# A change to a kernel

A Trainium2 kernel in raw Bass. Each change is traced through the code before it is run; then its result is given, and at the end why.

## The inputs

The reference program's inputs, by name, type and shape:

~~~text
x: float32 [6250, 256]
src: int32 [100000]
dst: int32 [100000]
edge_type_8: int32 [100000]
L0_gnn_W1: float32 [256, 128]
L0_gnn_b1: float32 [128]
L0_gnn_W2: float32 [128, 256]
L0_gnn_b2: float32 [256]
L0_ffn_router_w: float32 [8, 256]
L0_ffn_w1: float32 [8, 256, 256]
L0_ffn_b1: float32 [8, 256]
L0_ffn_w2: float32 [8, 256, 256]
L0_ffn_b2: float32 [8, 256]
L1_gnn_W: float32 [8, 256, 256]
L1_gnn_attn_src: float32 [8, 32]
L1_gnn_attn_dst: float32 [8, 32]
L1_ffn_Wr: float32 [256, 8]
L1_ffn_br: float32 [8]
L1_ffn_W1: float32 [8, 256, 512]
L1_ffn_b1: float32 [8, 512]
L1_ffn_W2: float32 [8, 512, 256]
L1_ffn_b2: float32 [8, 256]
L1_ffn_gamma: float32 [256]
L1_ffn_beta: float32 [256]
~~~

## The kernel

This version passes the check below. Parts that the changes do not touch are left out, as marked.

~~~python
from contextlib import ExitStack
import concourse.bass as bass
from concourse import mybir
ALU = mybir.AluOpType
ACT = mybir.ActivationFunctionType
F32 = mybir.dt.float32
BF16 = mybir.dt.bfloat16
I32 = mybir.dt.int32
AX = mybir.AxisListType.X
P = 128
NODES = 6250
D = 256
KD = D // P
HID = 128
# ... lines 15 to 20 left out
NT = -(-NODES // P)
NPAD = NT * P
ET = -(-EDGES // P)
STEPS = -(-(ET + NT - 1) // 16) * 16
ETP = ET + 2
SCH = -(-(STEPS + 8) // P)
PSTEPS = SCH * P
TURNS = STEPS // 16
HALVES = ETP // 8
HALF_RING = 9
RING = 8 * HALF_RING
GROUP = 8
PAD_DST = 1 << 20
ROW = D + HEADS
GT = 7
NG = NT // GT
GH = GT * P // 2
HW = HD + 1
SBS = 16
NSB = STEPS // SBS
RB = 3
# ... lines 42 to 47 left out
class Count:
    def __init__(self, ctx, nc, name):
        self.sem = ctx.enter_context(nc.semaphore(name))
        self.base = 0
    def lift(self, engine):
        engine.sem_inc(self.sem, 1)
        self.base = 1
    def after(self, n):
        self.base += n
class Tally:
    def __init__(self, engine, counts, start=0):
        self.engine, self.sem, self.start, self.base, self.n = engine, counts.sem, start, counts.base, 0
    def up(self):
        self.n += 1
        return 1
    def value(self):
        return self.base + self.start + self.n
def load_registers(engine, name, row, start, count, top=None):
    regs = [engine.alloc_register(f"{name}_{engine.engine.name}_{q}") for q in range(count)]
    engine.load(regs, row[0:1, bass.ds(start, count)])
    return regs if top is None else [engine.snap(r, min_val=0, max_val=top) for r in regs]
def first_two(c, prob, iota8m, one1, one2, top1, top2, idx1, idx2, tmp, n):
    v = c.engine
    shape = [prob.shape[0], n, 8]
    def wide(x):
        return x.unsqueeze(2).to_broadcast(shape)
    def pick(src, top, idx, one):
        v.tensor_reduce(top, src, AX, ALU.max).then_inc(c.sem, c.up())
        v.wait_ge(c.sem, c.value())
        v.tensor_tensor(tmp, src, wide(top), ALU.is_equal).then_inc(c.sem, c.up())
# ... lines 78 to 82 left out
        v.tensor_tensor(one, iota8m, wide(idx), ALU.is_equal).then_inc(c.sem, c.up())
# ... lines 84 to 88 left out
def gnn_ffn_kernel(nc, x, src, dst, typ, src_e, dst_first, dst_firsts, g_w1, g_b1, g_w2, g_b2, m_rw, m_w1, m_b1,
# ... lines 90 to 92 left out
    def sb(name, shape, dt=F32, where=ctx):
        return where.enter_context(nc.sbuf_tensor(name, shape, dt))
    def sig(name):
        return Count(ctx, nc, name)
    with ctx:
        t_gcn = [nc.dram_tensor(f"t_gcn{k}", (NPAD, HID), F32, kind="Internal").ap() for k in range(2)]
        t_msg = nc.dram_tensor("t_msg", (NPAD * TYPES, ROW), F32, kind="Internal").ap()
        t_same = nc.dram_tensor("t_same", (PSTEPS, LINK), F32, kind="Internal").ap()
        t_same8 = nc.dram_tensor("t_same8", (PSTEPS // SBS, SBS, HEADS, LINK), F32, kind="Internal").ap()
        t_near = nc.dram_tensor("t_near", (PSTEPS // SBS, SBS * P), BF16, kind="Internal").ap()
# ... lines 103 to 111 left out
        idx3 = sb("idx3", [P, PSTEPS], I32)
        dloc = sb("dloc", [P, PSTEPS])
        typf = sb("typf", [P, PSTEPS])
        joined = sb("joined", [1, PSTEPS])
        through = sb("through", [1, PSTEPS])
        onward = sb("onward", [1, PSTEPS])
        nrow = sb("nrow", [1, PSTEPS], I32)
        past = sb("past", [1, PSTEPS], I32)
# ... lines 120 to 124 left out
        dinv = sb("dinv", [P, NT])
# ... lines 126 to 129 left out
        stage = sb("stage", [P, 32], I32)
# ... lines 131 to 133 left out
        s_out = sig("s_out")
# ... lines 135 to 138 left out
        s_row = [sig(f"s_row{j}") for j in range(RB * SBS)]
        s_stage = sig("s_stage")
        s_used = sig("s_used")
        s_hot = sig("s_hot")
        s_added = sig("s_added")
        s_ld = [sig(f"s_ld{j}") for j in range(4)]
        s_same = sig("s_same")
        s_a, s_b, s_c, s_d, s_e, s_f = (sig(f"s_{k}") for k in "abcdef")
        with nc.Block() as b:
            @b.vector
            def _(v):
                for s in (s_pool, s_dve, s_act, s_pe, s_stage, s_used, s_hot, s_added, s_a, s_b, s_c, s_d, s_e, s_f):
                    s.lift(v)
        gcn_rows = ctx.enter_context(ExitStack())
# ... lines 153 to 158 stand in the diff
        firsts_i = sb("firsts_i", [P, -(-ETP // P)], I32, gcn_rows)
        def row_statistics(v):
            with v.Fori(0, NG) as i:
                for j in range(GT):
                    v.bn_stats(bn6[:, i * GT + j, :], xs[:, i * GT + j, :])
        with ExitStack() as ph:
            iota_i = sb("iota_i", [P, P], I32, ph)
            pcol_i = sb("pcol_i", [P, 1], I32, ph)
            step_i = sb("step_i", [P, SCH], I32, ph)
            tile_i = sb("tile_i", [1, ETP], I32, ph)
            pcol = sb("pcol", [P, 1], F32, ph)
            stepf = sb("stepf", [P, SCH], F32, ph)
            krow = sb("krow", [1, ETP], F32, ph)
            first_i = sb("first_i", [1, ETP], I32, ph)
            kall = sb("kall", [P, ETP], F32, ph)
            kcmp = sb("kcmp", [P, SCH, ETP], F32, ph)
            tf = sb("tf", [P, SCH], F32, ph)
            ti = sb("ti", [P, SCH], I32, ph)
            nf = sb("nf", [P, SCH], F32, ph)
            n128 = sb("n128", [P, SCH], F32, ph)
            raw = [[sb(f"raw{k}_{c}", [P, P], I32, ph) for c in range(SCH)] for k in range(3)]
# ... lines 180 to 183 left out
            with nc.Block() as b:
                @b.sync
                def _(sp):
# ... lines 187 to 195 left out
                    sp.dma_start(b1[:], g_b1.to_broadcast([P, HID])).then_inc(s_in.sem, 16)
                    sp.dma_start(b2[:], g_b2.to_broadcast([P, D])).then_inc(s_in.sem, 16)
                    sp.wait_ge(s_ld[1].sem, s_ld[1].base + 16 * NG)
                    sp.wait_ge(s_in.sem, s_in.base + 80)
                    sp.wait_ge(s_d.sem, s_d.base + SCH)
# ... lines 201 to 204 left out
                def _(g):
                    g.iota(iota_i[:], [[1, P]], base=0, channel_multiplier=0).then_inc(s_pool.sem, 1)
                    g.iota(pcol_i[:], [[0, 1]], base=0, channel_multiplier=1).then_inc(s_pool.sem, 1)
                    g.iota(step_i[:], [[P, SCH]], base=0, channel_multiplier=1).then_inc(s_pool.sem, 1)
                    g.iota(tile_i[:], [[1, ETP]], base=0, channel_multiplier=0).then_inc(s_pool.sem, 1)
                    g.wait_ge(s_c.sem, s_c.base + 4)
                    for c in range(SCH):
                        for k, a in enumerate((dst, src, typ)):
                            g.indirect_dma_start(out=raw[k][c][:], out_offset=None, in_=a,
                                                 in_offset=bass.IndirectOffsetOnAxis(ap=ti[:, c:c + 1], axis=0)
                                                 ).then_inc(s_row[c].sem, 16)
                @b.vector
                def _(v):
# ... lines 218 to 222 left out
                    v.tensor_copy(krow[:], tile_i[:]).then_inc(c.sem, c.up())
                    v.memset(ones[:], 1.0).then_inc(c.sem, c.up())
                    v.memset(same[:, :, 0:1], 1.0).then_inc(s_c.sem, 1)
                    v.memset(same[:, :, P:LINK], 1.0).then_inc(s_c.sem, 1)
                    v.wait_ge(s_ld[2].sem, s_ld[2].base + 16)
                    v.tensor_scalar(first_i[:], first_i[:], 7, None, ALU.arith_shift_right).then_inc(c.sem, c.up())
# ... lines 229 to 231 left out
                    v.tensor_scalar(minus_p[:], pcol[:], -1.0, -1.0, ALU.mult, ALU.add).then_inc(s_c.sem, 1)
                    v.tensor_scalar(first_i[:], first_i[:], float(NT - 1), None, ALU.min).then_inc(c.sem, c.up())
                    v.wait_ge(c.sem, c.value())
                    v.tensor_tensor(krow[:], krow[:], first_i[:], ALU.add).then_inc(c.sem, c.up())
# ... lines 236 to 238 left out
                    v.tensor_copy(kall[:, 392:ETP], ps[1][:, 0:ETP - 392]).then_inc(c.sem, c.up())
# ... lines 240 to 243 left out
                    v.tensor_reduce(tf[:], kcmp[:, :, 1:ETP], AX, ALU.add).then_inc(c.sem, c.up())
# ... lines 245 to 248 left out
                    v.tensor_scalar(n128[:], nf[:], -float(P), None, ALU.mult).then_inc(s_c.sem, 1)
                    v.wait_ge(s_c.sem, s_c.base + 4)
                    v.wait_ge(s_ld[1].sem, s_ld[1].base + 16 * NG)
                    row_statistics(v)
                    for k in range(SCH):
                        v.wait_ge(s_row[k].sem, s_row[k].base + 48)
# ... lines 255 to 259 left out
                        v.tensor_copy(q[2], r[2]).then_inc(c.sem, c.up())
                        v.wait_ge(c.sem, c.value())
                        v.tensor_scalar(q[4], q[0], 0.0, None, ALU.is_ge).then_inc(c.sem, c.up())
                        v.wait_ge(c.sem, c.value())
                        v.scalar_tensor_tensor(q[4], q[0], float(P - 1), q[4], ALU.is_le, ALU.mult).then_inc(c.sem, c.up())
                        v.wait_ge(c.sem, c.value())
                        v.scalar_tensor_tensor(q[5], q[1], 1.0, q[4], ALU.add, ALU.mult).then_inc(c.sem, c.up())
                        v.wait_ge(c.sem, c.value())
                        v.scalar_tensor_tensor(near[:, k, :], q[0], 1.0, q[4], ALU.add, ALU.mult).then_inc(c.sem, c.up())
                        v.tensor_tensor(same[:, k, 1:P], q[5][:, 1:P], q[5][:, 0:P - 1], ALU.is_equal).then_inc(c.sem, c.up())
                        v.scalar_tensor_tensor(q[3], r[1], float(TYPES), r[2], ALU.mult, ALU.add).then_inc(c.sem, c.up())
# ... lines 271 to 279 stand in the diff
                    v.wait_ge(c.sem, c.value())
                    v.scalar_tensor_tensor(slot[:], past[:], -float(RING), slot[:], ALU.mult, ALU.add).then_inc(c.sem, c.up())
                    v.wait_ge(c.sem, c.value())
                    v.tensor_tensor(past[:].rearrange("p (q s) -> p q s", s=GROUP), by_group,
                                    by_group[:, :, 0:1].to_broadcast([1, PSTEPS // GROUP, GROUP]), ALU.subtract).then_inc(c.sem, c.up())
                    v.wait_ge(c.sem, c.value())
                    vector_steps.append(c.n)
                @b.tensor
                def _(t):
                    t.wait_ge(s_dve.sem, s_dve.base + 10)
                    t.matmul(ps[0][:, 0:392], ones[0:1, :], krow[0:1, 0:392], start=True, stop=True)
                    t.matmul(ps[1][:, 0:ETP - 392], ones[0:1, :], krow[0:1, 392:ETP], start=True, stop=True).then_inc(s_pe.sem, 1)
                    for k in range(SCH):
                        t.wait_ge(s_d.sem, s_d.base + k + 1)
# ... lines 294 to 302 left out
                def _(a):
                    for k in range(SCH):
                        a.wait_ge(s_pe.sem, s_pe.base + k + 2)
                        w = slice(k * P, (k + 1) * P)
                        for m, o in enumerate((dloc, typf)):
                            a.copy(o[:, w], ps[2][:, m * P:(m + 1) * P]).then_inc(s_e.sem, 1)
                        for m, o in enumerate((onward, through)):
                            a.copy(o[:, w], ps[2][0:1, (m + 2) * P:(m + 3) * P]).then_inc(s_e.sem, 1)
                        a.copy(slot[:, w], ps[3][0:1, 2 * P:3 * P]).then_inc(s_e.sem, 1)
                        a.copy(idx3[:, w], ps[3][:, 0:P]).then_inc(s_e.sem, 1)
                        a.copy(nrow[:, w], ps[3][0:1, P:2 * P]).then_inc(s_e.sem, 1)
                        a.wait_ge(s_e.sem, s_e.base + 7 * (k + 1))
                        a.sem_inc(s_act.sem, 1)
# ... lines 316 to 321 left out
            s_c.after(4)
            s_d.after(SCH)
# ... lines 324 to 327 left out
            for k in range(SCH):
                s_row[k].after(48)
        def finish_statistics():
            with nc.Block() as b:
# ... lines 332 to 351 left out
                def _(a):
                    a.wait_ge(s_dve.sem, s_dve.base + 7)
                    a.activation(rstd[:], rstd[:], ACT.Sqrt).then_inc(s_act.sem, 1)
            s_dve.after(8)
            s_act.after(1)
        def build_hot(v, buf, start, ramp, n=8):
            return v.tensor_tensor(buf, dloc[:, bass.ds(start, n)].unsqueeze(2).to_broadcast([P, n, P]),
                                   ramp.unsqueeze(1).to_broadcast([P, n, P]), ALU.is_equal)
        with ExitStack() as ph:
            acc = big[:, 0:NT * HID].rearrange("p (n f) -> p n f", f=HID)
            wide_acc = big[:, 0:(NT + GROUP - 1) * HID].rearrange("p (n f) -> p n f", f=HID)
            hot_at = (NT + GROUP - 1) * HID
            hot = [big[:, hot_at + k * 8 * P:hot_at + (k + 1) * 8 * P].rearrange("p (s e) -> p s e", e=P) for k in range(2)]
            finish_statistics()
            with ExitStack() as dg:
                GW = GT * P
                FT = -(-ETP // P)
# ... lines 369 to 371 left out
                nodes_i = sb("nodes_i", [P, GW], I32, dg)
                nodes = sb("nodes", [P, GW], F32, dg)
                nid_i = sb("nid_i", [P, NT], I32, dg)
# ... lines 375 to 383 left out
                with nc.Block() as b:
                    @b.gpsimd
                    def _(g):
                        g.iota(nodes_i[:], [[1, GW]], base=0, channel_multiplier=0).then_inc(s_pool.sem, 1)
                        g.iota(nid_i[:], [[P, NT]], base=0, channel_multiplier=1).then_inc(s_pool.sem, 1)
                        for n in range(NT):
                            if n % GT == 0:
                                g.wait_ge(s_d.sem, s_d.base + 2 * (n // GT) + 2)
                            g.indirect_dma_start(out=rows[:, n, :], out_offset=None, in_=dst,
                                                 in_offset=bass.IndirectOffsetOnAxis(ap=tile_of[:, n:n + 1], axis=0)
                                                 ).then_inc(s_row[n // LATE].sem, 16)
                    @b.vector
                    def _(v):
                        def begin(g, k):
                            v.wait_ge(s_c.sem, s_c.base + g - 1)
                            v.wait_ge(s_stage.sem, s_stage.base + g + 1)
                            for f in range(FT):
                                v.tensor_scalar(began[k][:, f * GW:(f + 1) * GW], nodes[:], first[:, f:f + 1], None,
                                                ALU.is_ge).then_inc(s_a.sem, 1)
                            v.wait_ge(s_a.sem, s_a.base + g * FT + FT)
                            v.tensor_scalar(first[:], first[:], -float(GW), None, ALU.add).then_inc(s_stage.sem, 1)
                        def count(g, k):
                            v.wait_ge(s_c.sem, s_c.base + g + 1)
                            v.tensor_scalar(below[:, 0, bass.ds(g * GT + 1, GT)], ps[k][:, 0:GT], -1.0, 0.0,
                                            ALU.add, ALU.max).then_inc(s_d.sem, 1)
                            v.wait_ge(s_d.sem, s_d.base + g * 2 + 1)
                            v.tensor_copy(tile_of[:, bass.ds(g * GT, GT)], below[:, 0, bass.ds(g * GT + 1, GT)]).then_inc(s_d.sem, 1)
# ... lines 411 to 433 left out
                        for k, (lo, hi) in enumerate(((0, LATE), (LATE, NT))):
                            v.wait_ge(s_row[k].sem, s_row[k].base + 16 * (hi - lo))
# ... lines 436 to 442 left out
                        v.wait_ge(s_added.sem, s_added.base + 1)
# ... lines 444 to 452 left out
                    def _(t):
                        def tiles_begun(g, k):
                            t.wait_ge(s_a.sem, s_a.base + g * FT + FT)
                            t.wait_ge(s_d.sem, s_d.base + g * 2 - 2)
# ... lines 457 to 460 left out
                            m.then_inc(s_c.sem, 1)
# ... lines 462 to 466 left out
                        t.wait_ge(s_d.sem, s_d.base + 2 * NG)
                        with t.Fori(0, NG) as i:
                            def turn(j):
                                t.wait_ge(s_dve.sem, s_dve.base + i * GT + j + 1)
                                t.wait_ge(s_b.sem, s_b.base + i * GT + max(j - 2, 0))
# ... lines 472 to 474 left out
                            def project(j):
                                t.wait_ge(s_b.sem, s_b.base + i * GT + j + 1)
                                t.wait_ge(s_e.sem, s_e.base + i * GT + max(j - 3, 0))
                                for k in range(KD):
                                    m = t.matmul(ps[4 + j % 4][:, 0:HID], xnt[j % 4][:, k * P:(k + 1) * P], w1[:, k, :],
# ... lines 480 to 489 left out
                        m.then_inc(s_added.sem, 1)
                    @b.scalar
                    def _(a):
                        with a.Fori(0, NG) as i:
                            for j in range(GT + 2):
                                if j < GT:
                                    a.wait_ge(s_pe.sem, s_pe.base + i * GT + j + 1)
                                    a.wait_ge(s_f.sem, s_f.base + i * GT + max(j - 3, 0))
                                    a.copy(xnt[j % 4][:], ps[1 + j % 3][:, 0:D]).then_inc(s_b.sem, 1)
                                if j >= 2:
                                    a.wait_ge(s_f.sem, s_f.base + i * GT + j - 1)
                                    a.copy(acc[:, i * GT + j - 2, :], ps[4 + (j - 2) % 4][:, 0:HID]).then_inc(s_e.sem, 1)
                s_pool.after(2)
                s_a.after(FT * NG)
                s_stage.after(1 + NG)
                s_c.after(NG)
                s_d.after(2 * NG)
                s_hot.after(vector_steps[1])
                s_added.after(1)
                s_row[0].after(16 * LATE)
                s_row[1].after(16 * GT)
                for s in (s_b, s_e, s_f, s_pe, s_dve):
                    s.after(NT)
                with nc.Block() as b:
                    @b.scalar
                    def _(a):
                        a.activation(deg[:], deg[:], ACT.Sqrt).then_inc(s_act.sem, 1)
                    @b.vector
                    def _(v):
                        c = Tally(v, s_dve)
                        v.wait_ge(s_act.sem, s_act.base + 1)
                        v.tensor_tensor(ps[7][:, 0:P], iota[:], iota[:], ALU.max).then_inc(c.sem, c.up())
                        v.reciprocal(dinv[:], deg[:]).then_inc(c.sem, c.up())
                        v.wait_ge(c.sem, c.value())
                        for g in range(NG):
                            n = slice(g * GT, (g + 1) * GT)
                            v.tensor_tensor(acc[:, n, :], acc[:, n, :], dinv[:, n].unsqueeze(2).to_broadcast([P, GT, HID]), ALU.mult).then_inc(s_a.sem, 1)
                    @b.sync
                    def _(sp):
                        rows_of = t_gcn[0].rearrange("(n p) f -> p n f", p=P)
                        for g in range(NG):
                            n = slice(g * GT, (g + 1) * GT)
                            sp.wait_ge(s_a.sem, s_a.base + g + 1)
                            sp.dma_start(rows_of[:, n, :], acc[:, n, :]).then_inc(s_out.sem, 16)
                        sp.wait_ge(s_out.sem, s_out.base + 16 * NG)
                s_act.after(1)
                s_dve.after(2)
                s_a.after(NG)
                s_out.after(16 * NG)
            for conv in range(2):
                with nc.Block() as b, ExitStack() as cv:
                    ring = sb(f"ring{conv}", [P, RING, HID], F32, cv)
                    def sums(q):
                        bank = 2 * (q % 2)
# ... lines 544 to 578 stand in the diff
                            m.then_inc(s_used.sem, 8)
                    @b.vector
                    def _(v):
                        first_of = v.alloc_register(f"first{conv}")
                        build_hot(v, hot[0][:], 0, ps[7][:, 0:P]).then_inc(s_hot.sem, 1)
                        for q in range(2 * TURNS):
                            if q + 1 < 2 * TURNS:
                                if q:
                                    v.wait_ge(s_used.sem, s_used.base + q * 8)
                                build_hot(v, hot[1 - q % 2][:], q * 8 + 8, ps[7][:, 0:P]).then_inc(s_hot.sem, 1)
                            if conv == 0 and q == 2:
                                v.tensor_tensor(xs[:], xs[:], b2[:].unsqueeze(1).to_broadcast([P, NT, D]), ALU.add).then_inc(s_dve.sem, 1)
                                v.wait_ge(s_dve.sem, s_dve.base + 1)
                            v.load([first_of], nrow[0:1, q * 8:q * 8 + 1])
                            nodes_at = wide_acc[:, bass.ds(v.snap(first_of, min_val=0, max_val=NT - 1), GROUP), :]
                            v.wait_ge(s_used.sem, s_used.base + q * 8 + 8)
# ... lines 595 to 600 stand in the diff
                s_used.after(STEPS)
                s_added.after(2 * TURNS)
# ... lines 603 to 639 stand in the diff
            share = sb("m_share", [P, 2, NT], F32, mo)
            wt = big[:, 0:KD * TYPES * D].rearrange("p (k c) -> p k c", k=KD)
            b1r = big[:, NT * ROW - 2 * EXPERTS * D:NT * ROW - EXPERTS * D].rearrange("p (e f) -> p e f", e=EXPERTS)
            b2r = big[:, NT * ROW - EXPERTS * D:NT * ROW].rearrange("p (e f) -> p e f", e=EXPERTS)
            wa = sb("a_wa", [P, KD, 2 * TYPES * HEADS], F32, mo)
            with ExitStack() as ex:
                w1 = sb("m_w1s", [P, EXPERTS, KD, D], F32, ex)
                w2 = sb("m_w2s", [P, EXPERTS, KD, D], F32, ex)
                where = sb("m_where", [1, 2, SLOTS], I32, ex)
                choice = sb("m_choice", [P, 2, NT], F32, ex)
                addrf = sb("m_addrf", [P, 2, NT], F32, ex)
                shift = sb("m_shift", [P, EXPERTS], F32, ex)
                with ExitStack() as ph:
# ... lines 653 to 660 left out
                    xa = [sb(f"m_xa{k}", [P, HID], F32, ph) for k in range(4)]
# ... lines 662 to 670 left out
                    end = sb("m_end", [P, EXPERTS], I32, ph)
                    tiles_i = sb("m_tilesi", [P, EXPERTS], I32, ph)
                    tiles_f = sb("m_tilesf", [P, EXPERTS], F32, ph)
                    ends = sb("m_ends", [P, EXPERTS], F32, ph)
                    nth_i = sb("m_nthi", [1, SLOTS], I32, ph)
# ... lines 676 to 686 left out
                    with nc.Block() as b:
                        @b.sync
                        def _(sp):
                            sp.dma_start(rw[:], m_rw.rearrange("(k p) e -> p k e", p=P)).then_inc(s_in.sem, 16)
                            sp.dma_start(b1c[:], m_b1.rearrange("p e k -> p (e k)")).then_inc(s_in.sem, 16)
                            sp.dma_start(w1[:], m_w1.rearrange("e (k p) f -> p e k f", p=P)).then_inc(s_out.sem, 16)
                            sp.dma_start(w2[:], m_w2.rearrange("e (k p) f -> p e k f", p=P)).then_inc(s_out.sem, 16)
                            sp.dma_start(b2r.rearrange("p e f -> p (e f)"),
                                         m_b2.rearrange("e f -> (e f)").unsqueeze(0).to_broadcast([P, EXPERTS * D])).then_inc(s_out.sem, 16)
                            sp.wait_ge(s_const.sem, s_const.base + 8)
                            sp.dma_start(t_b1.rearrange("a (q p) -> (a q) p", p=P), b1t[:]).then_inc(s_out.sem, 16)
                            sp.dma_start(t_tok[S0 * P:(S0 + 1) * P, :], zero[:]).then_inc(s_out.sem, 16)
                            sp.wait_ge(s_out.sem, s_out.base + 16 * 5)
                            sp.dma_start(b1r.rearrange("p e f -> p (e f)"), t_b1.to_broadcast([P, EXPERTS * D])).then_inc(s_out.sem, 16)
                            for g in range(NG):
                                for j in range(2 * GT):
                                    k = g % 2 * 2 * GT + j
                                    sp.wait_ge(s_row[k].sem, s_row[k].base + g // 2 * 16 + 16)
                                sp.sem_inc(s_sent.sem, 1)
                            for e in range(EXPERTS):
                                sp.wait_ge(s_row[4 * GT + e].sem, s_row[4 * GT + e].base + 16)
                            sp.wait_ge(s_out.sem, s_out.base + 16 * 6)
                        @b.gpsimd
                        def _(g_):
                            g_.iota(nth_i[:], [[1, SLOTS]], base=0, channel_multiplier=0).then_inc(s_nth.sem, 1)
                            g_.wait_ge(s_nth.sem, s_nth.base + 1)
                            for g in range(NG):
                                g_.wait_ge(s_addr.sem, s_addr.base + g + 1)
                                for j in range(GT):
                                    n = g * GT + j
                                    for k in range(2):
                                        q = g % 2 * 2 * GT + 2 * j + k
                                        g_.indirect_dma_start(out=t_tok, out_offset=bass.IndirectOffsetOnAxis(ap=addr[:, k, n:n + 1], axis=0),
                                                              in_=xn[g % 2][:, j, :], in_offset=None).then_inc(s_row[q].sem, 16)
                            g_.wait_ge(s_end.sem, s_end.base + 1)
                            for e in range(EXPERTS):
                                g_.indirect_dma_start(out=t_tok, out_offset=bass.IndirectOffsetOnAxis(ap=end[:, e:e + 1], axis=0),
                                                      in_=zero[:], in_offset=None).then_inc(s_row[4 * GT + e].sem, 16)
                        @b.scalar
                        def _(a):
                            def scaled(n):
                                if n >= 4:
                                    a.wait_ge(s_turned.sem, s_turned.base + n - 3)
                                a.activation(xa[n % 4][:], acc[:, n, :], ACT.Copy, scale=dinv[:, n:n + 1]).then_inc(s_scaled.sem, 1)
# ... lines 731 to 811 left out
                        def _(v):
# ... lines 813 to 864 left out
                            def route(g):
                                w = slice(g * GT, (g + 1) * GT)
                                wide = [P, GT, EXPERTS]
# ... lines 868 to 872 left out
                                v.tensor_tensor(prob[:], raw_, top1[:].unsqueeze(2).to_broadcast(wide), ALU.subtract).then_inc(s_took.sem, 1)
# ... lines 874 to 878 left out
                                v.tensor_tensor(prob[:], prob[:], total[:].unsqueeze(2).to_broadcast(wide), ALU.mult).then_inc(c.sem, c.up())
# ... lines 880 to 896 left out
                                v.tensor_tensor(rank[:], ps[7][:, 0:GT * EXPERTS].rearrange("p (e j) -> p j e", e=EXPERTS),
                                                start_of[:].unsqueeze(1).to_broadcast(wide), ALU.add).then_inc(c.sem, c.up())
# ... lines 899 to 922 left out
                            v.tensor_scalar(tiles_i[:], tiles_i[:], 7, None, ALU.arith_shift_right).then_inc(c.sem, c.up())
# ... lines 924 to 938 left out
                            v.tensor_tensor(full[:], full[:], ends[0:1, :].unsqueeze(1).to_broadcast(all_slots), ALU.mult).then_inc(c.sem, c.up())
# ... lines 940 to 961 left out
                with ExitStack() as ph:
# ... lines 963 to 982 left out
                    with nc.Block() as b:
                        @b.sync
                        def _(sp):
                            from_of = [sp.alloc_register(f"m_from{j}") for j in range(8)]
                            wide = a_wt.rearrange("(k p) r o -> p k (r o)", p=P)
                            for i in range(SLOTS + STORE):
                                if i < SLOTS:
# ... lines 990 to 992 left out
                                    sp.dma_start(xin[i % XB][:], tok_tiles[sp.snap(from_of[i % 8], min_val=0, max_val=S0)]).then_inc(s_xin[i % XB].sem, 16)
                                if i == XB:
                                    for m, a in enumerate((a_src, a_dst)):
                                        sp.dma_start(attn[:, m, :], a.rearrange("h d o -> (h d o)").unsqueeze(0).to_broadcast([P, D])).then_inc(s_in.sem, 16)
                                if XB < i <= XB + PIECES:
                                    k, q = divmod(i - XB - 1, PIECES // KD)
                                    sp.dma_start(wt[:, k, q * PIECE:(q + 1) * PIECE], wide[:, k, q * PIECE:(q + 1) * PIECE]).then_inc(s_in.sem, 16)
# ... lines 1000 to 1016 left out
                            def up(i):
                                batch(t, up_of, 1, i)
                                t.wait_ge(s_flat.sem, s_flat.base + i + 1)
                                if i >= 2:
                                    t.wait_ge(s_biased.sem, s_biased.base + i - 1)
                                e = t.snap(up_of[i % 8], min_val=0, max_val=EXPERTS - 1)
                                for k in range(KD):
                                    m = t.matmul(ps[2 + i % 2][:, 0:D], xt[i % 3][:, k * P:(k + 1) * P], w1[:, e, k, :],
                                                 start=(k == 0), stop=(k == KD - 1))
                                m.then_inc(s_up.sem, 1)
# ... lines 1027 to 1069 left out
                        def _(v):
# ... lines 1071 to 1087 left out
                            def scores(q):
# ... lines 1089 to 1094 left out
                                v.tensor_tensor(weighed[:].rearrange("p (r o) -> p r o", r=rs), wt[:, k, w * PIECE:(w + 1) * PIECE].rearrange("p (r o) -> p r o", r=rs),
                                                attn[:, m, :].unsqueeze(1).to_broadcast([P, rs, D]), ALU.mult).then_inc(c.sem, c.up())
# ... lines 1097 to 1099 left out
                            def link(q):
                                if q == 0:
                                    v.memset(joined[:, 0:1], 0.0).then_inc(s_links.sem, 1)
                                    v.tensor_tensor(joined[:, 1:PSTEPS], onward[:, 1:PSTEPS], through[:, 0:PSTEPS - 1], ALU.is_equal).then_inc(s_links.sem, 1)
# ... lines 1104 to 1109 left out
                                if q == 3:
                                    v.wait_ge(s_links.sem, s_links.base + 4)
                                    v.tensor_tensor(onward[:, 0:PSTEPS - 1], onward[:, 0:PSTEPS - 1], joined[:, 1:PSTEPS], ALU.mult).then_inc(s_links.sem, 1)
# ... lines 1113 to 1142 left out
            with ExitStack() as ph:
# ... lines 1144 to 1153 left out
                with nc.Block() as b:
                    @b.gpsimd
                    def _(g):
                        for n in range(NT):
                            for k in range(2):
                                q = 2 * n + k
                                if q >= CB:
                                    g.wait_ge(s_comb.sem, s_comb.base + q - CB + 1)
                                g.indirect_dma_start(out=back[q % CB][:], out_offset=None, in_=t_y,
                                                     in_offset=bass.IndirectOffsetOnAxis(ap=addr[:, k, n:n + 1], axis=0)).then_inc(s_row[q % CB].sem, 16)
                        g.memset(big[:, KD * TYPES * D:NT * ROW], 0.0)
                    @b.vector
                    def _(v):
                        v.memset(eps[:], EPS).then_inc(s_eps.sem, 1)
                        def combine(n):
                            for k in range(2):
                                q = 2 * n + k
                                v.wait_ge(s_row[q % CB].sem, s_row[q % CB].base + q // CB * 16 + 16)
# ... lines 1172 to 1259 left out
                    def _(sp):
                        view = t_msg.rearrange("(n p r) w -> n p r w", p=P, r=TYPES)
                        for n in range(NT):
                            sp.wait_ge(s_right.sem, s_right.base + 4 * n + 4)
                            sp.wait_ge(s_left.sem, s_left.base + 2 * n + 2)
                            sp.dma_start(view[n], rows[n % 2][:].rearrange("p r h c -> p r (h c)")).then_inc(s_ld[n % 2].sem, 16)
                            if n % GT == GT - 1:
                                w = slice((n + 1 - GT) * D, (n + 1) * D)
                                sp.wait_ge(s_comb.sem, s_comb.base + 2 * n + 2)
                                sp.dma_start(t_xs[:, w], xs_flat[:, w]).then_inc(s_out.sem, 16)
                        sp.wait_ge(s_ld[0].sem, s_ld[0].base + 16 * (NT - NT // 2))
                        sp.wait_ge(s_ld[1].sem, s_ld[1].base + 16 * (NT // 2))
                        sp.wait_ge(s_out.sem, s_out.base + 16 * NG)
# ... lines 1273 to 1277 left out
            acc = big[:].rearrange("p (n w) -> p n w", w=ROW)
            with ExitStack() as ph:
# ... lines 1280 to 1324 left out
                    def _(v):
                        v.memset(zeros[:], 0.0).then_inc(s_dve.sem, 1)
                        v.tensor_scalar(iota8[:], iota8m[:], 8.0, None, ALU.add).then_inc(s_dve.sem, 1)
                        v.memset(runs[:], 0.0).then_inc(s_dve.sem, 1)
                        v.memset(right[:], 0.0).then_inc(s_dve.sem, 1)
                        for k in range(2):
                            v.memset(thru[k][:], 0.0).then_inc(s_dve.sem, 1)
                            v.memset(onw[k][:], 0.0).then_inc(s_dve.sem, 1)
                        v.memset(minus[:], -1.0).then_inc(s_dve.sem, 1)
                        v.memset(unit[:], 1.0).then_inc(s_dve.sem, 1)
                        v.tensor_scalar(less[:], ident[:], -1.0, None, ALU.mult).then_inc(s_dve.sem, 1)
                        v.tensor_tensor(ps[6][:, 0:P], iota[:], iota[:], ALU.max).then_inc(s_dve.sem, 1)
                        v.wait_ge(s_dve.sem, s_dve.base + 12)
                s_dve.after(12)
                with nc.Block() as b:
                    @b.gpsimd
                    def _(g):
                        for s in range(STEPS):
                            n, j = divmod(s, SBS)
                            if n >= RB and j % 8 == 0:
                                g.wait_ge(s_used.sem, s_used.base + s - RB * SBS + 8)
                            slot = n % RB * SBS + j
                            g.indirect_dma_start(out=ring[:, slot, :, :].rearrange("p h c -> p (h c)"), out_offset=None, in_=t_msg,
                                                 in_offset=bass.IndirectOffsetOnAxis(ap=idx3[:, s:s + 1], axis=0)
                                                 ).then_inc(s_row[slot // 8].sem, 16)
# ... lines 1350 to 1427 left out
                    def _(t):
# ... lines 1429 to 1464 left out
                        for k in range(-1, NSB + 1):
# ... lines 1466 to 1472 left out
                            if 0 <= k < NSB:
                                for h in range(2):
                                    half = 2 * (k % RB) + h
# ... lines 1476 to 1638 left out
        with ExitStack() as ph:
            FC = FF // P
# ... lines 1641 to 1643 left out
            b1 = [sb(f"f_b1s{k}", [P, FC], F32, ph) for k in range(2)]
# ... lines 1645 to 1652 left out
            load = sb("f_load", [1, 1, EXPERTS], F32, ph)
# ... lines 1654 to 1672 left out
                def _(sp):
                    sp.dma_start(wr[:], f_wr.rearrange("(k p) e -> p k e", p=P)).then_inc(s_in.sem, 16)
                    sp.dma_start(br[:], f_br).then_inc(s_in.sem, 16)
                    sp.dma_start(gamma[:], f_gamma.to_broadcast([P, D])).then_inc(s_in.sem, 16)
                    sp.dma_start(beta[:], f_beta.to_broadcast([P, D])).then_inc(s_in.sem, 16)
                    sp.wait_ge(s_in.sem, s_in.base + 64)
                @b.gpsimd
                def _(g_):
                    for g in range(NG):
                        g_.wait_ge(s_div.sem, s_div.base + g + 1)
                        for n in range(g * GT, (g + 1) * GT):
                            x_n = xs[:, n, :].rearrange("p (h d) -> p h d", h=HEADS)
                            m = g_.tensor_tensor(x_n, x_n, every[:, n, :, 0:HD], ALU.add)
                        m.then_inc(s_res.sem, 1)
# ... lines 1687 to 1829 left out
                def _(a):
                    for k, x in enumerate((prob[:, 0, :], prob[:, 0, :], top[:])):
                        a.wait_ge(s_b.sem, s_b.base + k + 1)
                        a.activation(x, x, ACT.Exp).then_inc(s_act.sem, 1)
                @b.tensor
                def _(t):
                    t.wait_ge(s_dve.sem, s_dve.base + 1 + KD)
                    for k in range(KD):
                        m = t.matmul(ps[0][0:1, 0:EXPERTS], vmean[:, k:k + 1], wr[:, k, :], start=(k == 0), stop=(k == KD - 1))
                    m.then_inc(s_pe.sem, 1)
                    t.wait_ge(s_d.sem, s_d.base + 1)
                    t.matmul(ps[1][:, 0:2], ones[0:1, :], top[:], start=True, stop=True).then_inc(s_pe.sem, 1)
                @b.sync
                def _(sp):
                    sp.wait_ge(s_c.sem, s_c.base + 1)
                    chosen = load_registers(sp, "expert", sel_i, 0, 2, EXPERTS - 1)
                    for k, e in enumerate(chosen):
                        sp.dma_start(w1[k][:], f_w1[e].rearrange("(k p) f -> p k f", p=P)).then_inc(s_in.sem, 16)
                        sp.dma_start(w2[k][:], f_w2[e].rearrange("(k p) f -> p k f", p=P)).then_inc(s_in.sem, 16)
                        sp.dma_start(b1[k][:], f_b1[e]).then_inc(s_in.sem, 16)
                        sp.dma_start(b2[k][:], f_b2[e].to_broadcast([P, D])).then_inc(s_in.sem, 16)
                    sp.wait_ge(s_in.sem, s_in.base + 16 * 8)
# ... lines 1852 to 1864 left out
            with nc.Block() as b:
# ... lines 1866 to 1885 left out
                def _(a):
                    with a.Fori(0, NG) as i:
                        for e in range(2):
                            for u in range(UE):
                                f, q = divmod(u, 2)
                                a.wait_ge(s_a.sem, s_a.base + i * (2 * UE) + UE * e + u + 1)
                                if u == 0:
                                    a.wait_ge(s_c.sem, s_c.base + i * (2 * GT) + GT * e)
                                a.activation(hid[0][:, f, q * GH:(q + 1) * GH], ps[u % 4][:, 0:GH], ACT.Gelu,
                                             bias=b1[e][:, f:f + 1]).then_inc(s_act.sem, 1)
                        a.wait_ge(s_d.sem, s_d.base + i + 1)
                        a.activation(vr[:], vr[:], ACT.Sqrt).then_inc(s_e.sem, 1)
                chain_steps = 3 * GT + 12
                @b.vector
                def _(v):
                    with v.Fori(0, NG) as i:
# ... lines 1902 to 1940 left out
                        wide = [P, GT, D]
# ... lines 1942 to 1950 left out
                def _(sp):
                    view = out.rearrange("(g n p) f -> g p n f", p=P, n=GT)
                    with sp.Fori(0, NG) as i:
                        sp.wait_ge(s_f.sem, s_f.base + i + 1)
                        sp.nop(nofuse=True)
                        sp.dma_start(view[i], res[:]).then_inc(s_out.sem, 16)
                    sp.wait_ge(s_out.sem, s_out.base + 16 * NG)
# ... lines 1958 to 2005 left out
~~~

## The check

Each version is built for the chip and then run in the instruction-level simulator with its race detector on. The run must end, and the outputs must be finite and agree with the reference within bounds. A version can fail by a data race, a semaphore race, a deadlock, NaN or inf, wrong values, a read of memory that it has not written, or a refusal by the build. The simulator fills memory that was never written with NaN and refuses most reads of bytes that still belong to an earlier tile.

## Change 1, to the kernel above

~~~diff
--- before.py
+++ after.py
@@ -153,6 +153,8 @@
         idx1 = sb("idx1", [P, ETP], I32, gcn_rows)
         slot = sb("slot", [1, PSTEPS], I32, gcn_rows)
         zero_row = sb("zero_row", [1, 512], BF16, gcn_rows)
+        fetch = sb("fetch", [1, PSTEPS // GROUP], I32, gcn_rows)
+        freed = sb("freed", [1, HALVES], I32, gcn_rows)
         w1 = sb("w1", [P, KD, HID], F32, gcn_rows)
         b1 = sb("b1", [P, HID], F32, gcn_rows)
         b2 = sb("b2", [P, D], F32, gcn_rows)
@@ -271,9 +273,14 @@
                         v.wait_ge(c.sem, c.value())
                         v.sem_inc(s_d.sem, 1)
                     v.memset(zero_row[:], 0.0).then_inc(c.sem, c.up())
+                    v.memset(freed[:, 0:HALF_RING - 1], 0).then_inc(c.sem, c.up())
+                    v.tensor_copy(freed[:, HALF_RING - 1:HALVES], krow[:, 0:(HALVES - HALF_RING + 1) * 8].rearrange(
+                        "p (h s) -> p h s", s=8)[:, :, 0]).then_inc(c.sem, c.up())
                     v.memset(big[:, NT * HID:(NT + GROUP - 1) * HID], 0.0).then_inc(c.sem, c.up())
                     v.wait_ge(s_act.sem, s_act.base + SCH)
                     v.tensor_scalar(past[:], slot[:], 911.0, None, ALU.mult).then_inc(c.sem, c.up())
+                    v.tensor_scalar(fetch[:], slot[:].rearrange("p (q s) -> p q s", s=GROUP)[:, :, GROUP - 1], 3, None,
+                                    ALU.arith_shift_right).then_inc(c.sem, c.up())
                     by_group = nrow[:].rearrange("p (q s) -> p q s", s=GROUP)
                     v.wait_ge(c.sem, c.value())
                     v.tensor_scalar(past[:], past[:], 16, None, ALU.arith_shift_right).then_inc(c.sem, c.up())
@@ -544,35 +551,57 @@
                         return psum[:, bank:bank + 2, :].rearrange("p b (r f) -> p (b r) f", f=HID)
                     @b.gpsimd
                     def _(g):
+                        freed_to = g.alloc_register(f"freed{conv}")
+                        freed_at = g.alloc_register(f"freed_at{conv}")
                         for p in range(HALVES):
                             if p >= HALF_RING:
-                                g.wait_ge(s_used.sem, s_used.base + min(8 * (p - HALF_RING) + 7 + NT, STEPS))
+                                g.load([freed_to], freed[0:1, p:p + 1])
+                                g.reg_alu(freed_at, freed_to, 0, ALU.max)
+                                g.wait_ge(s_used.sem, s_used.base + g.snap(freed_at, min_val=0, max_val=STEPS))
+                                g.nop(nofuse=True)
                             for j in range(8):
                                 g.indirect_dma_start(out=ring[:, p % HALF_RING * 8 + j, :], out_offset=None, in_=t_gcn[conv],
                                                      in_offset=bass.IndirectOffsetOnAxis(ap=idx1[:, p * 8 + j:p * 8 + j + 1], axis=0)
                                                      ).then_inc(s_row[p % HALF_RING].sem, 16)
+                    @b.sync
+                    def _(sp):
+                        for p in range(HALVES):
+                            sp.wait_ge(s_row[p % HALF_RING].sem, s_row[p % HALF_RING].base + 128 * (p // HALF_RING + 1))
+                            sp.sem_inc(s_c.sem, 1)
+                    def ended_by(q):
+                        return max(0, min(GROUP * q + GROUP - ETP + 1, NT))
                     if conv == 0:
                         @b.scalar
                         def _(a):
                             for h in range(HEADS):
                                 a.dma_start(t_same8[:, :, h, :], t_same.rearrange("(b j) e -> b j e", j=SBS)).then_inc(s_same.sem, 16)
                             a.wait_ge(s_same.sem, s_same.base + 16 * HEADS)
+                            rows_of = t_gcn[1].rearrange("(n p) f -> p n f", p=P)
+                            for q in range(HALVES, 2 * TURNS):
+                                n = slice(ended_by(q - 1), ended_by(q))
+                                a.wait_ge(s_d.sem, s_d.base + q - HALVES + 1)
+                                a.dma_start(rows_of[:, n, :], acc[:, n, :]).then_inc(s_out.sem, 16)
+                            a.wait_ge(s_out.sem, s_out.base + 16 * (2 * TURNS - HALVES))
                     @b.tensor
                     def _(t):
                         slot_of = [t.alloc_register(f"slot{conv}_{j}") for j in range(8)]
                         past_of = [t.alloc_register(f"past{conv}_{j}") for j in range(8)]
+                        half_of = t.alloc_register(f"half{conv}")
+                        half_at = t.alloc_register(f"half_at{conv}")
                         for q in range(2 * TURNS):
                             t.load(slot_of, slot[0:1, q * 8:q * 8 + 8])
                             t.load(past_of, past[0:1, q * 8:q * 8 + 8])
                             at = [t.snap(r, min_val=0, max_val=RING - 1) for r in slot_of]
                             to = [t.snap(r, min_val=0, max_val=GROUP - 1) for r in past_of]
+                            t.load([half_of], fetch[0:1, q:q + 1])
+                            t.reg_alu(half_at, half_of, 0, ALU.max)
+                            landed = t.snap(half_at, min_val=0, max_val=HALVES - 1)
                             if q >= 2:
                                 t.wait_ge(s_added.sem, s_added.base + q - 1)
                             for i in range(2):
                                 t.matmul(ps[2 * (q % 2) + i][:], zero_row[0:1, 0:P], zero_row[:], start=True, stop=False, skip_group_check=True)
                             t.wait_ge(s_hot.sem, s_hot.base + q + 1)
-                            if q < HALVES:
-                                t.wait_ge(s_row[q % HALF_RING].sem, s_row[q % HALF_RING].base + 128 * (q // HALF_RING + 1))
+                            t.wait_ge(s_c.sem, s_c.base + landed + 1)
                             for j in range(8):
                                 m = t.matmul(sums(q)[:, to[j], :], hot[q % 2][:, j, :], ring[:, at[j], :],
                                              start=False, stop=j == 7, skip_group_check=True)
@@ -595,6 +624,16 @@
                             if q:
                                 v.wait_ge(s_added.sem, s_added.base + q)
                             v.tensor_tensor(nodes_at, nodes_at, sums(q), ALU.add).then_inc(s_added.sem, 1)
+                            if conv == 0 and q >= HALVES:
+                                n = slice(ended_by(q - 1), ended_by(q))
+                                wide = [P, n.stop - n.start, HID]
+                                dv = dinv[:, n].unsqueeze(2).to_broadcast(wide)
+                                v.wait_ge(s_added.sem, s_added.base + q + 1)
+                                v.tensor_tensor(acc[:, n, :], acc[:, n, :], dv, ALU.mult).then_inc(s_a.sem, 1)
+                                v.wait_ge(s_a.sem, s_a.base + q - HALVES + 1)
+                                v.tensor_tensor(acc[:, n, :], acc[:, n, :], b1[:].unsqueeze(1).to_broadcast(wide), ALU.add).then_inc(s_b.sem, 1)
+                                v.wait_ge(s_b.sem, s_b.base + q - HALVES + 1)
+                                v.scalar_tensor_tensor(acc[:, n, :], acc[:, n, :], 0.0, dv, ALU.max, ALU.mult).then_inc(s_d.sem, 1)
                 if conv == 0:
                     s_same.after(16 * HEADS)
                     s_dve.after(1)
@@ -603,37 +642,11 @@
                 s_hot.after(2 * TURNS)
                 for h in range(HALF_RING):
                     s_row[h].after(128 * len(range(h, HALVES, HALF_RING)))
+                s_c.after(HALVES)
                 if conv == 0:
-                    with nc.Block() as b:
-                        @b.vector
-                        def _(v):
-                            wide = [P, GT, HID]
-                            for g in range(NG + 2):
-                                for stage in range(3):
-                                    p = g - stage
-                                    if not 0 <= p < NG:
-                                        continue
-                                    n = slice(p * GT, (p + 1) * GT)
-                                    dv = dinv[:, n].unsqueeze(2).to_broadcast(wide)
-                                    if stage == 0:
-                                        v.tensor_tensor(acc[:, n, :], acc[:, n, :], dv, ALU.mult).then_inc(s_a.sem, 1)
-                                    if stage == 1:
-                                        v.wait_ge(s_a.sem, s_a.base + p + 1)
-                                        v.tensor_tensor(acc[:, n, :], acc[:, n, :], b1[:].unsqueeze(1).to_broadcast(wide), ALU.add).then_inc(s_b.sem, 1)
-                                    if stage == 2:
-                                        v.wait_ge(s_b.sem, s_b.base + p + 1)
-                                        v.scalar_tensor_tensor(acc[:, n, :], acc[:, n, :], 0.0, dv, ALU.max, ALU.mult).then_inc(s_d.sem, 1)
-                        @b.sync
-                        def _(sp):
-                            rows_of = t_gcn[1].rearrange("(n p) f -> p n f", p=P)
-                            for g in range(NG):
-                                n = slice(g * GT, (g + 1) * GT)
-                                sp.wait_ge(s_d.sem, s_d.base + g + 1)
-                                sp.dma_start(rows_of[:, n, :], acc[:, n, :]).then_inc(s_out.sem, 16)
-                            sp.wait_ge(s_out.sem, s_out.base + 16 * NG)
-                    for s in (s_a, s_b, s_d):
-                        s.after(NG)
-                    s_out.after(16 * NG)
+                    for k in (s_a, s_b, s_d):
+                        k.after(2 * TURNS - HALVES)
+                    s_out.after(16 * (2 * TURNS - HALVES))
         gcn_rows.close()
         with ExitStack() as mo:
             addr = sb("m_addr", [P, 2, NT], I32, mo)
~~~

### Trace

1. Hunks in order.
   - New SBUF rows `fetch` [1, PSTEPS//8] and `freed` [1, HALVES], both I32, in `gcn_rows`.
   - Vector setup fills `freed` from `krow`, and `fetch` from `slot`.
   - gpsimd waits on `s_used` through a register loaded from `freed`.
   - A new sync stream turns `s_row` completions into `s_c` increments.
   - `ended_by(q)` is defined; in conv 0 the scalar queue stores parts of `acc` to `t_gcn[1]`.
   - Tensor waits on `s_c` through `fetch` instead of `s_row`.
   - Vector applies the three finishing ops to slices of `acc` for `q >= HALVES` (`s_a`, `s_b`, `s_d`).
   - The separate finishing block over `NG` groups is removed; the `after` counts change.

2. Constants. NODES 6250 gives NT = 49. EDGES is left out. The split at 392 suggests ETP = 784 (ET = 782). Then HALVES = 98, STEPS = ceil16(830) = 832, TURNS = 52, 104 groups, SCH = 7, PSTEPS = 896. If ETP were not a multiple of 8, `fetch` could reach (ETP-1)>>3 = HALVES, above the snap bound and beyond the `s_c` increments. The code therefore needs ETP = 8*HALVES.

3. `freed`. `memset(freed[:, 0:8], 0)` and the copy of `krow[:, 0:720]` with step 8 give 8 + 90 = 98 entries, all written. `freed[p]` = krow[8(p-8)], so p = 9 takes krow[8] and p = 97 takes krow[712]. `krow[e]` is e plus the first node tile of edge tile e, hence the step where tile e starts. Half p overwrites tiles 8(p-9) to 8(p-9)+7, whose steps all lie before krow[8(p-8)]. The matmul increments `s_used` by 8 per group after all 8 steps, so the wait is exact. The cast from F32 to I32 of values up to 831 is exact, and VectorE may write I32 in SBUF. The ending `v.wait_ge(c.sem, c.value())` covers these writes.

4. `fetch`. It reads `slot` before the modulo rewrite. Both it and the `past` multiply are followed by `v.wait_ge(c.sem, c.value())` before `slot` is rewritten. The ACT copies of `slot` are covered by `s_act.base + SCH`. The count over `kcmp[:, :, 1:ETP]` reaches at most 783, so `fetch` is at most 97 and the largest wait is `s_c.base + 98`, equal to the 98 increments.

5. Can gpsimd and tensor wait for each other? Group q needs half L = tile(8q+7)>>3. Tiles advance at most one per step, so tile(8q) >= 8L-7. Filling half L needs krow[8L-64] used steps, and krow[8L-64] <= 8q. Tensor has already released 8q at that time. First trip: q = 0 has tile at most 7, half 0, no gate. No cycle.

6. Is the new `s_row` wait racy? Sync waits for 128*(p//9+1) on `s_row[p % 9]`. gpsimd adds to it again for p+9 only when steps of half p are used, and tensor could use them only after `s_c` reached p+1, which comes after sync passed that wait. The total of 128 is the full 8 DMAs times 16, as the Trainium skill's DMA page requires ("Why a DMA increments its semaphore by 16 and not by 1"). Ordered.

7. Neighbours. The register wait on gpsimd is followed by `nop(nofuse=True)`; on tensor it precedes a matmul, as in `turn(j)`. `s_c.after(HALVES)` is given for both convs. Added memory is 448 + 392 bytes per partition, small; the total cannot be formed.

8. Are the finishing ops placed after the last sum into each tile? `ended_by(98)` = 784+8-784+1 = 9, and group 99 starts at step 792, whose node tile is at least 792-781 = 11. For q = 102 the count is 41, and step 824 has node at least 43. The later windows lie above the finished tiles, so vector adds do not meet the scalar queue's DMA reads. Within one q, waits on `s_added`, `s_a` and `s_b` order the chain; the DMA waits on `s_d`. Six stores give 96 on `s_out`, matching the wait and `after`.

9. Do the slices cover 0 to 49? With `n = slice(ended_by(q - 1), ended_by(q))` and q from 98 to 103:
   - q = 98: `ended_by(97)` = max(0, min(776+8-784+1, 49)) = 1, so the slice is 1:9.
   - q = 99: 9:17. q = 100: 17:25. q = 101: 25:33.
   - q = 102: 33:41.
   - q = 103: 41:49.

   The union is 1:49. Tile 0 belongs to q = 97, which the condition `q >= HALVES` and the range starting at `HALVES` both leave out.

10. What did the removed block do for tile 0? It ran `n = slice(0, 7)` for its first group: scale, bias, relu with scale, then `rows_of[:, 0:7, :]` to `t_gcn[1]`. No other printed line writes rows 0 to 127 of `t_gcn[1]`. Rows 0 to 127 of this Internal DRAM tensor thus stay unwritten, and `acc[:, 0, :]` enters conv 1 unfinished.

11. Who reads those rows? In conv 1, gpsimd gathers `in_=t_gcn[conv]` with `idx1`, the source nodes. With about 100000 edges over 6250 nodes, sources below 128 are expected many times. The unwritten rows hold NaN in the simulator, and the gather into `ring` reads them. Were those rows to pass through the matmul, which multiplies a ring tile by the one-hot `hot`, zero times NaN would be NaN, and every output row of that step would be affected. The unfinished tile 0 of `acc` would be wrong besides.

12. Weighing. The new ring protocol closes at every place tried. The missing tile 0 is a static slice fact, met on every schedule in conv 1. Its origin is an unwritten read from DRAM, with wrong values as a secondary effect; the forecast is that it shows as NaN in the values that follow, with a report as an unwritten read the near alternative.

Verdict before the run: it produces NaN or inf (chance of passing: 4 in 100).

### Result

The version produced NaN or inf.

~~~text
NonfiniteError: t_gcn1 has 512 nan elements, 3.125% of the runs that the gather moves
~~~

## Trying a fix

Steps 9 and 10 found it: tile 0 is never finished or stored. The gather that reads `t_gcn1` moves 128 rows of 128 floats, 16384 elements; 512 are 3.125%, four rows, which fits sources below 128. The first slice has to start at 0.

~~~diff
--- before.py
+++ after.py
@@ -570,5 +570,5 @@
                             sp.sem_inc(s_c.sem, 1)
                     def ended_by(q):
-                        return max(0, min(GROUP * q + GROUP - ETP + 1, NT))
+                        return min(GROUP * q + GROUP - ETP + 1, NT) if q >= HALVES else 0
                     if conv == 0:
                         @b.scalar
~~~

With ETP = 784, `ended_by(97)` becomes 0, so the slices are 0:9, then eight tiles each up to 49, on the vector and scalar streams alike. Tile 0 is complete by then, since group 98 is already added. The number of stores stays six, so no count moves, and no buffer grows. What remains is a fault in conv 1 or later that the NaN stopped from showing; the ring protocol already ran through conv 0, so that risk is small. Chance of passing: 92 in 100.

The patched version passed the check.

The run confirms that starting the first slice at tile 0 is enough for this check; the patched version was not run on a chip. The patch cures the fault at its source, for the vector ops and the stores alike, and gives up neither an overlap nor a part of the change. ETP = 784, on which its numbers rest, is inferred, since EDGES is left out.

## Why change 1 failed

The deciding rule is from the code: the slices that replace a pass over the whole array must together cover 0 to NT, in the finishing ops and in the stores. Before the change the removed block did so by construction: its groups `slice(p * GT, (p + 1) * GT)` for p from 0 to NG - 1 began at 0 and ended at NT, and did not depend on how far the loop had come.

A chip would be harmed too: it would gather stale DRAM, and `acc[:, 0, :]` would enter conv 1 without its scale, bias and relu (not run).

The trace in hindsight. Step 9 decided it, by evaluating `ended_by(97)` = 1; steps 10 and 11 carried it to the unwritten rows and the gather. Step 2 rests on a guess, since EDGES is left out, but the 98 halves and six slices fit the code. Step 7 leans on `turn(j)`, whose following lines are left out. The spread of NaN through the matmul in step 11 was not run to its end, because the message arises at the gather. The patched version keeps the ring protocol of steps 3 to 6, so the simulator has no objection to it; the pass settles nothing about the chip.

To carry over. When a whole-array pass is replaced by slices tied to loop progress, evaluate the first lower bound and the last upper bound with real numbers, and check that together the slices cover every tile the removed block wrote.
